# A change to a kernel

A Trainium2 kernel in raw Bass. Each change is traced through the code before it is run; then its result is given, and at the end why.

## The inputs

The reference program's inputs, by name, type and shape:

~~~text
L0_attn_x: float32 [8, 2048, 512]
L0_attn_A: float32 [64, 64]
L0_attn_dt_A: float32 []
L0_attn_B_w: float32 [64, 512]
L0_attn_B_b: float32 [64]
L0_attn_C_w: float32 [64, 512]
L0_attn_C_b: float32 [64]
L0_attn_D_w: float32 [512, 64]
L0_attn_D_b: float32 [512]
L0_attn_conv_w: float32 [512, 1, 3]
L0_attn_conv_b: float32 [512]
L0_attn_gate_w: float32 [1024, 512]
L0_attn_gate_b: float32 [1024]
L0_attn_ln_in_g: float32 [512]
L0_attn_ln_in_b: float32 [512]
L0_attn_ln_st_g: float32 [64]
L0_attn_ln_st_b: float32 [64]
L0_ffn_W: float32 [512, 512]
L0_ffn_b: float32 [512]
L0_ffn_V_r: float32 [512, 32]
L0_ffn_C: float32 [512, 32]
~~~

## The kernel

This version passes the check below. Parts that the changes do not touch are left out, as marked.

~~~python
from contextlib import ExitStack
import numpy as np
import concourse.bass as bass
from concourse import mybir
ALU = mybir.AluOpType
ACT = mybir.ActivationFunctionType
F32 = mybir.dt.float32
I32 = mybir.dt.int32
AX_X = mybir.AxisListType.X
P = 128
B = 8
T = 2048
H = 512
S = 64
R = 32
KH = H // P
CT = 64
NC = T // CT
TOK = B * CT
NJ = TOK // P
BJ = B // NJ
EPS = 1e-5
SQUARINGS = 20
WIDE = S + 1
TERMS = 12
NQ = 4
QT = CT // NQ
PAIRS = CT // 2
CR, CE, CD, CM, CM2, SLOT = 0, 1, 2, 2 + S, 2 + 2 * S, 2 + 3 * S
OUT = [f"out{j}" for j in range(NJ)]
D_IN = [f"d_in{q}" for q in range(NQ)]
W_IN = [f"w_in{q}" for q in range(NQ)]
VEC = ["ln_g", "ln_b", "conv_w0", "conv_w1", "conv_w2", "conv_b", "gate_b", "in_gate_b", "ffn_b"]
SMALL = {"A": (0, S), "AT": (S, S), "st_g": (2 * S, 1), "st_b": (2 * S + 1, 1), "C_b": (2 * S + 2, 1),
         "dt": (2 * S + 3, 1), "pow": (2 * S + 4, SQUARINGS), "inv": (2 * S + 4 + SQUARINGS, SQUARINGS)}
SMALL_W = 2 * S + 4 + 2 * SQUARINGS
T_USERS = [("z", k, "A") for k in range(KH)] + [("wr", 0, "C")] + [("x", k, "A") for k in range(KH)] \
    + [("o", j, "C") for j in range(NJ)] + [("d", h, "A") for h in range(2)]
M_USERS = [("ffn", m, "F", "abca"[m]) for m in range(KH)] + [("conv", k, "A", "de"[k % 2]) for k in range(KH)] \
    + [("ssm", m, "C", "bceb"[m]) for m in range(KH)] + [("ig", m, "A", "decd"[m]) for m in range(KH)] \
    + [("b", 0, "A", "e")] + [("gate", m, "F", "abca"[m]) for m in range(KH)] + [("c", 0, "A", "b")]
PE_Z = (0, 0, 3, 3)
PE_FFN = (1, 2, 4, 5) + tuple(range(6, 18))
PE_W = range(9, 13)
PE_X = (18, 18, 21, 21)
PE_SSM = (19, 20, 22, 23)
PE_IG = range(24, 40)
PE_O = range(30, 46)
PE_B = range(40, 44)
PE_GATE = range(44, 60)
PE_D = (46, 50, 54, 58)
PE_C = range(60, 64)
V_CONV = (3, 4, 5, 6, 7, 8, 9, 10, 11, 12, 13, 14, 17, 18, 19, 20)
V_YS = (15, 16)
V_SG = (21, 22, 23, 24, 25, 26, 27, 28)
V_XG = (29, 30, 33, 34, 37, 38, 41, 42)
V_ADD = (35, 36, 39, 40, 43, 44, 47, 48)
V_G = (49, 50, 53, 54, 57, 58, 61, 62)
POOL_LN = range(33, 46)
PE_GATE_LAST = range(30, 46)
V_G_LAST = (37, 38, 41, 42, 49, 50, 53, 54)
PE_HALO = (0, 0, 1, 1)
PE_Z0 = (2, 2, 3, 3)
PE_WPRIME = (4, 5, 10, 11)
DVE_WPRIME = (9, 10, 12, 13)
DVE_CONV = (4, 5, 6, 7)
PE_IG0 = (8, 8, 9, 9, 10, 10, 11, 11, 12, 12, 13, 13, 14, 14, 15, 15)
PE_X0 = (10, 10, 12, 12)
DVE_XG0 = (11, 13, 15, 17)
DVE_STATS2 = (14, 15, 16, 17)
PE_B0 = (14, 16, 17, 18)
PE_C0 = (17, 18, 19, 19)
def build(nc, x, ident_d, gateT_d, WT_d, VT_d, CrT_d, BT_d, CwT_d, DT_d, vec_d, small_d, Bb_d, out):
    with ExitStack() as ctx:
        def sb(name, shape, dt=F32):
            return ctx.enter_context(nc.sbuf_tensor(name, shape, dt))
        def sem(name):
            return ctx.enter_context(nc.semaphore(name))
        ident = sb("ident", [P, P])
        gateT = sb("gateT", [P, KH, 2 * H])
        WT = sb("WT", [P, KH, H])
        BT = sb("BT", [P, KH, P])
        CwT = sb("CwT", [P, KH, P])
        DT = sb("DT", [P, H])
# ... lines 85 to 94 left out
        AC = sb("AC", [S, S])
        MT = sb("MT", [S, S])
# ... lines 97 to 100 left out
        xa = sb("xa", [P, NJ, H])
# ... lines 102 to 112 left out
        xg = sb("xg", [P, KH, TOK])
        G = [sb(f"G{p}", [P, KH, TOK]) for p in range(2)]
        cT = [sb(f"cT{p}", [S, TOK]) for p in range(2)]
# ... lines 116 to 118 left out
        wtok = sb("wtok", [P, NQ, CD + S])
        wr = sb("wr", [P, NQ, P])
        ys = sb("ys", [P, TOK])
# ... lines 122 to 128 left out
        banks = [ctx.enter_context(nc.psum_tensor(f"bank{n}", [P, TOK], F32)) for n in range(8)]
        scanP = banks[0]
        tbank = {}
        for n, (what, k, _) in enumerate(T_USERS):
            tbank[what, k] = banks[1 + n % 2]
        mbank = {(what, k): banks[{"a": 3, "b": 4, "c": 7, "d": 5, "e": 6}[bank]] for what, k, _, bank in M_USERS}
        cbank = [mbank["conv", k] for k in range(KH)]
        wbank = [banks[3 + k % 2] for k in range(KH)]
        names = """held consts bt_in gate_in weights_in halo_in xa_in xc_in dve_cleared pool_cleared pe_setup dve_setup halo_zeroed wprime_mm wprime_done bt_steps
            p_ready r_ready w_ready q_ready wT_ready rest_ready a_ready
            stats_done mv_done mean_done var_done ln_done z_done zfill y_done halo_y t1_done conv_half xnorm_done xn_done xfill xnT_done
            ig_mm igs_done xg_done b_mm dT_done dfill dtok_done c_mm cT_done
            ffn_mm silu_done gate_mm gates_done g_done
            wr_done wrfill sn_done ys_done ssm_mm sg_done ofill o_done""".split() + OUT + D_IN + W_IN
        s = {n: sem(n) for n in names}
        vcol = {n: i for i, n in enumerate(VEC)}
        def v_(name, k):
            return vec[:, vcol[name], k:k + 1]
        def sm(name):
            a, w = SMALL[name]
            return small[:, a:a + w]
        def released(user, i):
            what, k = user
            return {
                "z": lambda: ("y_done", KH, i + 2, k + 1),
                "x": lambda: ("xnT_done", KH, i + 1, k + 1),
                "wr": lambda: ("ys_done", 1, i, 0),
                "o": lambda: ("o_done", NJ, i - 1, k + 1),
                "ffn": lambda: ("silu_done", KH, i, k + 1),
                "gate": lambda: ("g_done", KH, i, k + 1),
                "ssm": lambda: ("sg_done", KH, i - 1, k + 1),
                "ig": lambda: ("xg_done", KH, i + 1, k + 1),
                "conv": lambda: ("xnorm_done", KH, i + 1, k + 1),
                "b": lambda: ("dT_done", 1, i + 1, 1),
                "d": lambda: ("dtok_done", 2, i + 1, k + 1),
                "c": lambda: ("cT_done", 1, i + 1, 1),
            }[what]()
        def parts_of(i, middle):
            if middle:
                return "AFC"
            return {-2: "z", -1: "A", 0: "AF", NC - 1: "FC", NC: "C"}.get(i, "AFC" if 0 < i < NC else "")
        def wait_for(eng, name, per, n, k):
            v = n * per + k
            if isinstance(v, int) and v <= 0:
                return
            eng.wait_ge(s[name], v)
        def wait_ln(eng, n, k):
            if n >= 0:
                wait_for(eng, "ln_done", LN_OPS, n, k - (LN_OPS - LN_Z if n > 0 else 0))
        def hold(eng):
            eng.sem_inc(s["held"], 1)
        def wait_bank(eng, users, what, k, i, middle):
            n = [u[:2] for u in users].index((what, k))
            bank_of = tbank if users is T_USERS else mbank
            back, at = 0, n
            while back < 4:
                at -= 1
                if at < 0:
                    at, back = len(users) - 1, back + 1
                same = bank_of[users[at][:2]] is bank_of[what, k]
                parts = parts_of(i if middle else i - back, middle)
                here = users[at][2] in parts or (parts == "z" and users[at][0] == "z")
                if same and here:
                    wait_for(eng, *released(users[at][:2], i - back))
                    return
        block = ctx.enter_context(nc.Block())
        @block.sync
        def _(sp):
            def load_x(dst, c, name):
                for b in range(B):
                    p0 = CT * (b % BJ)
                    sp.dma_start(dst[p0:p0 + CT, b // BJ, :], x[b, bass.ds(c * CT, CT), :]).then_inc(s[name], 16)
            for dst, src in [(small[:], small_d), (ident[:], ident_d), (vec[:], vec_d), (Bb[:], Bb_d)]:
                sp.dma_start(dst, src).then_inc(s["consts"], 16)
            for b in range(B):
                p0 = CT * (b % BJ)
                ends = x[b, :, :].rearrange("(m r) h -> m r h", r=CT)[:, 0:CT:CT - 1, :]
                sp.dma_start(xc[p0:p0 + CT, b // BJ, :], ends).then_inc(s["halo_in"], 16)
            by_rows = lambda a: a.rearrange("(k p) n -> p k n", p=P)
            sp.wait_ge(s["dve_cleared"], 1)
            sp.dma_start(BT[:, :, 0:S], by_rows(BT_d)).then_inc(s["bt_in"], 16)
            for dst, src in [(VT[:], VT_d), (CrT[:], CrT_d), (WT[:], by_rows(WT_d))]:
                sp.dma_start(dst, src).then_inc(s["weights_in"], 16)
            sp.dma_start(gateT[:], by_rows(gateT_d)).then_inc(s["gate_in"], 16)
            for dst, src in [(CwT[:, :, 0:S], by_rows(CwT_d)), (DT[0:WIDE, :], DT_d)]:
                sp.dma_start(dst, src).then_inc(s["gate_in"], 16)
            def send_d(c, q):
                if isinstance(c, int) and c == 0:
                    sp.wait_ge(s["pool_cleared"], 3)
                wait_for(sp, "dtok_done", 2, c, q // 2 + 1)
                hold(sp)
                wait_for(sp, W_IN[q], 16, c, 0)
                hold(sp)
                wait_for(sp, "w_ready", CT, c, 2 if q == NQ - 1 else QT * (q + 1) + 2 - CT)
                sp.dma_start(dw[0:B, QT * q:QT * q + QT, CD:SLOT],
                             dtok[:, q, :]).then_inc(s[D_IN[q]], 16)
            def send_w(c, q):
                wait_for(sp, "r_ready", CT, c, QT * q + QT)
                hold(sp)
                wait_for(sp, "wr_done", NQ, c, 0)
                sp.dma_start(wtok[:, q, :],
                             dw[0:B, QT * q:QT * q + QT, 0:CD + S]).then_inc(s[W_IN[q]], 16)
            def prefetch_xa(c):
                wait_for(sp, "xn_done", NJ, c, 0)
                hold(sp)
                load_x(xa, c, "xa_in")
            def reload_x(c):
                wait_for(sp, "z_done", NJ, c, NJ)
                hold(sp)
                wait_for(sp, "o_done", NJ, c, 0)
                hold(sp)
                load_x(xc, c, "xc_in")
            def send_out(c, j):
                wait_for(sp, "o_done", NJ, c, j + 1)
                hold(sp)
                for h in range(BJ):
                    sp.dma_start(out[BJ * j + h, bass.ds(c * CT, CT), :],
                                 o[CT * h:CT * h + CT, j, :]).then_inc(s[OUT[j]], 16)
            prefetch_xa(1)
            for q in range(NQ - 1):
                send_d(0, q)
            def iteration(i, parts, middle):
                if "C" in parts:
                    send_w(i - 1, NQ - 1)
                    reload_x(i - 1)
                if "F" in parts:
                    send_d(i, NQ - 1)
                if "A" in parts and (middle or i + 2 < NC):
                    prefetch_xa(i + 2)
                if "F" in parts:
                    send_w(i, 0)
                    send_w(i, 1)
                if "C" in parts:
                    for j in range(NJ):
                        send_out(i - 1, j)
                if "F" in parts:
                    send_w(i, 2)
                if "A" in parts:
                    for q in range(NQ - 1):
                        send_d(i + 1, q)
            iteration(0, "ASF", False)
            iteration(1, "ASFC", False)
            for i in range(2, NC - 2):
                iteration(i, "ASFC", True)
            iteration(NC - 2, "AFC", False)
            iteration(NC - 1, "FC", False)
            iteration(NC, "C", False)
            for name in OUT:
                sp.wait_ge(s[name], 16 * BJ * NC)
        @block.gpsimd
        def _(pool):
            nc.gpsimd.memset(minus_half[:], -0.5).then_inc(s["pool_cleared"], 1)
            nc.gpsimd.memset(dw[:, :, CD:CM], 0.0).then_inc(s["pool_cleared"], 1)
            pool.wait_ge(s["pool_cleared"], 2)
            nc.gpsimd.memset(dw[0:B, CT - 1, CR:CR + 1], -1.0)
            nc.gpsimd.memset(dw[0:B, :, CE:CE + 1], (S * EPS) ** 0.5).then_inc(s["pool_cleared"], 1)
            pool.wait_ge(s["dve_cleared"], 1)
            def step(i, t):
                wait_for(pool, "q_ready", CT, i, t + 1)
                nc.gpsimd.tensor_tensor(dw[0:B, t, CR:CR + 1], q[:], minus_half[0:B, 0:1],
                                        ALU.pow).then_inc(s["r_ready"], 1)
            def ln_op(n, k):
# ... lines 291 to 295 left out
                if k == 0:
                    if n < 3:
                        wait_for(pool, "mv_done", NJ, n, NJ)
                    else:
                        wait_for(pool, "var_done", NJ, n - 3, NJ)
                    wait_for(pool, "xn_done", NJ, n - 1, 0)
                wait_ln(pool, n, k)
                if k == 3:
# ... lines 304 to 324 left out
            for n in range(3):
                for k in range(LN_OPS if n else LN_Z):
                    ln_op(n, k)
            def iteration(i, parts):
                for t in range(CT):
                    if "F" in parts:
                        step(i, t)
                    if "S" in parts:
                        for k in range(LN_OPS):
                            if POOL_LN[k] == t:
                                ln_op(i + 3, k)
            iteration(0, "ASF")
            iteration(1, "ASFC")
            for i in range(2, NC - 2):
                iteration(i, "ASFC")
            iteration(NC - 2, "AFC")
            iteration(NC - 1, "FC")
            iteration(NC, "C")
        @block.scalar
        def _(act):
            a_ = nc.scalar.activation
            def normalise_z(n, src=xa):
                wait_ln(act, n, LN_Z)
                wait_for(act, "xfill", KH, n - 1, 0)
                for j in range(NJ):
                    a_(z[:, j, :], src[:, j, :], ACT.Identity, bias=ln[:, 6, j:j + 1],
                       scale=ln[:, 4, j:j + 1]).then_inc(s["z_done"], 1)
            def normalise_x(c, tiles):
                if tiles[0] == 0:
                    wait_ln(act, c + 1, LN_OPS)
                    wait_for(act, "zfill", KH, c + 1, KH)
                for j in tiles:
                    a_(z[:, j, :], xa[:, j, :], ACT.Identity, bias=ln[:, 5, j:j + 1],
                       scale=ln[:, 2, j:j + 1]).then_inc(s["xn_done"], 1)
            def row_means(n):
                wait_for(act, "xa_in", 16 * B, n, 0)
                wait_ln(act, n - 1, 3)
                wait_for(act, "var_done", NJ, n - 3, 0)
                for j in range(NJ):
                    wait_for(act, "mean_done", NJ, n - 3, j)
                    a_(unused[:], xa[:, j, :], ACT.Copy, scale=-1.0 / H,
                       accum_out=sums[:, 0, j:j + 1]).then_inc(s["mean_done"], 1)
            def row_vars(n):
                for j in range(NJ):
                    wait_for(act, "mean_done", NJ, n - 3, NJ)
                    wait_for(act, "var_done", NJ, n - 3, j)
                    a_(unused[:], xa[:, j, :], ACT.Square, bias=sums[:, 0, j:j + 1],
                       accum_out=sums[:, 1, j:j + 1]).then_inc(s["var_done"], 1)
            def make_y(c, k):
                wait_for(act, "zfill", KH, c + 1, k + 1)
                wait_for(act, "xnorm_done", KH, c - 1, k + 1)
                a_(y[:, k, :, 1:CT + 1], tbank["z", k][:].rearrange("p (b t) -> p b t", b=B),
                   ACT.Identity, bias=v_("ln_b", k), scale=v_("ln_g", k)).then_inc(s["y_done"], 1)
            def copy_halo(c):
                wait_for(act, "xnorm_done", KH, c, 0)
                nc.scalar.copy(y[:, :, :, 0:CT + 2:CT + 1],
                               halo[:, :, :, bass.ds(2 * c, 2, 3)]
                               ).then_inc(s["halo_y"], 1)
            def centre_tap(c, k):
                wait_for(act, "y_done", KH, c + 1, k + 1)
                if k == 0:
                    wait_for(act, "xg_done", KH, c, 0)
                elif k == 1:
                    wait_for(act, "dT_done", 1, c, 0)
                else:
                    wait_for(act, "xnorm_done", KH, c, k - 1)
                a_(cbank[k][:].rearrange("p (b t) -> p b t", b=B), y[:, k, :, 1:CT + 1],
                   ACT.Identity, bias=v_("conv_b", k), scale=v_("conv_w1", k)).then_inc(s["t1_done"], 1)
            def copy_xnT(c, k):
                wait_for(act, "xfill", KH, c, k + 1)
                wait_for(act, "ffn_mm", KH, c, 0)
                nc.scalar.copy(xnT[:, k, :], tbank["x", k][:]).then_inc(s["xnT_done"], 1)
            def input_gate(c, m):
                wait_for(act, "ig_mm", KH, c, m + 1)
                a_(mbank["ig", m][:], mbank["ig", m][:], ACT.Tanh, scale=0.5,
                   bias=v_("in_gate_b", m)).then_inc(s["igs_done"], 1)
            def copy_c(c, p):
                wait_for(act, "c_mm", 1, c, 1)
                wait_for(act, "ys_done", 1, c - 1, 0)
                a_(cT[p][:], mbank["c", 0][0:S, :], ACT.Identity, bias=sm("C_b"), scale=0.5).then_inc(s["cT_done"], 1)
            def copy_dT(c):
                wait_for(act, "b_mm", 1, c, 1)
                a_(dT[:].rearrange("p (q b t) -> p b q t", q=NQ, b=B),
                   mbank["b", 0][:].rearrange("p (b q t) -> p b q t", q=NQ, b=B),
                   ACT.Identity, bias=dbias[:]).then_inc(s["dT_done"], 1)
            def copy_dtok(c, h):
                wait_for(act, "dfill", 2, c, h + 1)
                for q in range(2 * h, 2 * h + 2):
                    wait_for(act, D_IN[q], 16, c, 0)
                nc.scalar.copy(dtok[:, 2 * h:2 * h + 2, :],
                               tbank["d", h][:, 0:6 * S].rearrange("p (q e) -> p q e", q=2)
                               ).then_inc(s["dtok_done"], 1)
            def ffn_silu(c, m, p):
                wait_for(act, "ffn_mm", KH, c, m + 1)
                if m == 0:
                    wait_for(act, "sg_done", KH, c - 1, 0)
                a_(G[p][:, m, :], mbank["ffn", m][:], ACT.Silu, bias=v_("ffn_b", m)).then_inc(s["silu_done"], 1)
            def gate_tanh(c, m):
                wait_for(act, "gate_mm", KH, c, m + 1)
                a_(mbank["gate", m][:], mbank["gate", m][:], ACT.Tanh, scale=0.5,
                   bias=v_("gate_b", m)).then_inc(s["gates_done"], 1)
            def state_normalise(c):
                wait_for(act, "wrfill", 1, c, 0)
                for q in range(NQ):
                    wait_for(act, W_IN[q], 16, c, 16)
                    a_(wr[:, q, 0:S], wtok[:, q, CD:CD + S], ACT.Copy,
                       scale=wtok[:, q, CR:CR + 1]).then_inc(s["wr_done"], 1)
            def state_affine(c):
                wait_for(act, "wrfill", 1, c, 1)
                bank = tbank["wr", 0][0:S, :]
                a_(bank, bank, ACT.Identity, bias=sm("st_b"), scale=sm("st_g")).then_inc(s["sn_done"], 1)
            for b in range(B):
                p0 = CT * (b % BJ)
                act.dma_start(xa[p0:p0 + CT, b // BJ, :], x[b, 0:CT, :]).then_inc(s["xa_in"], 16)
            act.wait_ge(s["dve_cleared"], 1)
            a_(o[0:1, 0, 0:1], ones[0:1, 0:1], ACT.Silu)
# ... lines 441 to 443 left out
            for k in range(KH):
                act.wait_ge(s["zfill"], k + 1)
                a_(halo[:, k, :, 1:2 * NC + 1], tbank["z", k][:].rearrange("p (b m) -> p b m", b=B), ACT.Identity,
                   bias=v_("ln_b", k), scale=v_("ln_g", k)).then_inc(s["y_done"], 1)
            normalise_z(1)
            def first_taps(c):
                for k in range(2):
                    make_y(c, k)
                for k in range(2):
                    centre_tap(c, k)
# ... lines 454 to 473 left out
            def iteration(i, p, parts):
                A, F, C = ("A" in parts), ("F" in parts), ("C" in parts)
                if A:
                    copy_halo(i + 1)
                    first_taps(i + 1)
                    make_y(i + 1, 2)
                if F:
                    ffn_silu(i, 0, p)
                if A:
                    make_y(i + 1, 3)
                if C:
                    state_normalise(i - 1)
                if A:
                    normalise_x(i + 1, (0, 1))
                    centre_tap(i + 1, 2)
                    normalise_x(i + 1, (2, 3))
                if F:
                    ffn_silu(i, 1, p)
                if A:
                    centre_tap(i + 1, 3)
                if C:
                    state_affine(i - 1)
                if F:
                    ffn_silu(i, 2, p)
                    ffn_silu(i, 3, p)
                if A:
                    for k in range(KH):
                        copy_xnT(i + 1, k)
                    if "S" in parts:
                        row_means(i + 3)
                    input_gate(i + 1, 0)
                    if "S" in parts:
                        row_vars(i + 3)
                    for m in range(1, KH):
                        input_gate(i + 1, m)
                    copy_dT(i + 1)
                if F:
                    gate_tanh(i, 0)
                if A:
                    copy_dtok(i + 1, 0)
                if F:
                    gate_tanh(i, 1)
                if F:
                    gate_tanh(i, 2)
                if A:
                    copy_dtok(i + 1, 1)
                if "S" in parts:
                    normalise_z(i + 3)
                if F:
                    gate_tanh(i, 3)
                if A:
                    copy_c(i + 1, 1 - p)
            iteration(0, 0, "ASF")
            iteration(1, 1, "ASFC")
            for i in range(2, NC - 2):
                iteration(i, i % 2, "ASFC")
            iteration(NC - 2, 0, "AFC")
            iteration(NC - 1, 1, "FC")
            iteration(NC, 0, "C")
        @block.vector
        def _(dve):
            done = [0]
            def link(ins):
                done[0] += 1
                ins.then_inc(s["dve_setup"], 1)
                dve.wait_ge(s["dve_setup"], done[0])
            V = nc.vector
            V.memset(ones[:], 1.0)
            V.memset(wT[:], 0.0)
            V.memset(Mscan[:], 0.0)
            V.memset(Dcat[:], 0.0)
# ... lines 545 to 551 left out
            for k in range(KH):
                V.memset(halo[:, k, :, 0:2 * NC + 2:2 * NC + 1], 0.0).then_inc(s["halo_zeroed"], 1)
            dve.wait_ge(s["consts"], 16 * 4)
            dve.wait_ge(s["dve_cleared"], 1)
            V.memset(ys[S:WIDE, :], 0.5)
            def half_stats(n, src, j, h):
                if j == 0 and h == 0:
                    wait_for(dve, "mv_done", NJ, n, 0)
                V.bn_stats(stats[:, j, h, :], src[:, j, H // 2 * h:H // 2 * (h + 1)]).then_inc(s["stats_done"], 1)
            def bn_stats(n, j, h):
                if j == 0 and h == 0:
                    wait_for(dve, "xa_in", 16 * B, n, 0)
                half_stats(n, xa, j, h)
            def aggregate(n):
                wait_for(dve, "stats_done", 2 * NJ, n, 2 * NJ)
                wait_ln(dve, n - 1, 3)
                hold(dve)
                for j in range(NJ):
                    V.bn_aggr(mv[:, j, :], stats[:, j, :, :].rearrange("p h e -> p (h e)")).then_inc(s["mv_done"], 1)
            TH, HH = TOK // 2, H // 2
            def left_tap(c, k, h):
                if h == 0:
                    wait_for(dve, "t1_done", KH, c, k + 1)
                if k == 0 and h == 0:
                    wait_for(dve, "halo_y", 1, c, 1)
                rows = slice(B // 2 * h, B // 2 * (h + 1))
                bank = cbank[k][:, TH * h:TH * (h + 1)].rearrange("p (b t) -> p b t", b=B // 2)
                V.scalar_tensor_tensor(out=bank, in0=y[:, k, rows, 0:CT], scalar=v_("conv_w0", k), in1=bank,
                                       op0=ALU.mult, op1=ALU.add).then_inc(s["conv_half"], 1)
            def right_tap(c, k, h, p):
                wait_for(dve, "conv_half", 2 * KH, c, 2 * k + h + 1)
                rows = slice(B // 2 * h, B // 2 * (h + 1))
                bank = cbank[k][:, TH * h:TH * (h + 1)].rearrange("p (b t) -> p b t", b=B // 2)
                ins = V.scalar_tensor_tensor(out=xnorm[p][:, k, TH * h:TH * (h + 1)].rearrange("p (b t) -> p b t", b=B // 2),
                                             in0=y[:, k, rows, 2:CT + 2], scalar=v_("conv_w2", k), in1=bank,
                                             op0=ALU.mult, op1=ALU.add)
                if h:
                    ins.then_inc(s["xnorm_done"], 1)
            def gated_x(c, m, h, p):
                if h == 0:
                    wait_for(dve, "igs_done", KH, c, m + 1)
                if m == 0 and h == 0:
                    wait_for(dve, "b_mm", 1, c, 0)
                    wait_for(dve, "xnorm_done", KH, c, KH)
                part = slice(TH * h, TH * (h + 1))
                ins = V.scalar_tensor_tensor(out=xg[:, m, part], in0=mbank["ig", m][:, part], scalar=1.0,
                                             in1=xnorm[p][:, m, part], op0=ALU.add, op1=ALU.mult)
                if h:
                    ins.then_inc(s["xg_done"], 1)
            def gated_silu(c, m, h, p):
                if h == 0:
                    wait_for(dve, "gates_done", KH, c, m + 1)
                    wait_for(dve, "silu_done", KH, c, m + 1)
                part = slice(TH * h, TH * (h + 1))
                ins = V.scalar_tensor_tensor(out=G[p][:, m, part], in0=mbank["gate", m][:, part], scalar=1.0,
                                             in1=G[p][:, m, part], op0=ALU.add, op1=ALU.mult)
                if h:
                    ins.then_inc(s["g_done"], 1)
            def state_times_c(c, h, p):
                if h == 0:
                    wait_for(dve, "sn_done", 1, c, 1)
                    wait_for(dve, "cT_done", 1, c, 1)
                    wait_for(dve, "ssm_mm", KH, c, 0)
                rows = slice(B // 2 * h, B // 2 * (h + 1))
                by_time = lambda a: a.rearrange("p (b q t) -> p b q t", b=B, q=NQ)[:, rows]
                ins = V.tensor_tensor(by_time(ys[0:S, :]),
                                      tbank["wr", 0][0:S, :].rearrange("p (q b t) -> p b q t", b=B, q=NQ)[:, rows],
                                      by_time(cT[p][:]), ALU.mult)
                if h:
                    ins.then_inc(s["ys_done"], 1)
            def gated_ssm(c, m, h, p):
                if h == 0:
                    wait_for(dve, "ssm_mm", KH, c, m + 1)
                if m == 0 and h == 0:
                    wait_for(dve, "g_done", KH, c, KH)
                    wait_for(dve, "ofill", NJ, c, 0)
                part = slice(TH * h, TH * (h + 1))
                ins = V.tensor_tensor(sgT[:, m, part], mbank["ssm", m][:, part], G[p][:, m, part], ALU.mult)
                if h:
                    ins.then_inc(s["sg_done"], 1)
            def add_x(c, j, h):
                if h == 0:
                    wait_for(dve, "ofill", NJ, c, j + 1)
                    wait_for(dve, OUT[j], 16 * BJ, c, 0)
                if j == 0 and h == 0:
                    wait_for(dve, "xc_in", 16 * B, c, 16 * B)
                part = slice(HH * h, HH * (h + 1))
                ins = V.tensor_tensor(o[:, j, part], tbank["o", j][:, part], xc[:, j, part], ALU.add)
                if h:
                    ins.then_inc(s["o_done"], 1)
            def square_sum(i, t):
                wait_for(dve, "w_ready", CT, i, t + 1)
                w_eps = dw[0:B, t, CE:CD + S]
                V.scalar_tensor_tensor(out=wq[:], in0=w_eps, scalar=1.0 / S, in1=w_eps, op0=ALU.mult, op1=ALU.mult,
                                       accum_out=q[:]).then_inc(s["q_ready"], 1)
            def even_step(i, t):
                before = (t - 1) % CT
                r = dw[0:B, before, CR:CR + 1]
                if i == 0 and t == 0:
                    wait_for(dve, D_IN[0], 16, i, 16)
                wait_for(dve, "r_ready", CT, i, t)
                wait_for(dve, "a_ready", PAIRS, i, t // 2)
                V.scalar_tensor_tensor(out=dw[0:B, t, CD:CM], in0=dw[0:B, before, CM:CM2], scalar=r,
                                       in1=dw[0:B, t, CD:CM], op0=ALU.mult, op1=ALU.add).then_inc(s["w_ready"], 1)
                square_sum(i, t)
                wait_for(dve, "p_ready", PAIRS, i, t // 2 + 1)
# ... lines 658 to 660 left out
            def odd_step(i, t):
# ... lines 662 to 665 left out
                V.scalar_tensor_tensor(out=dw[0:B, t, CD:CM], in0=dw[0:B, before, CM:CM2], scalar=r,
                                       in1=dw[0:B, t, CD:CM], op0=ALU.mult, op1=ALU.add).then_inc(s["w_ready"], 1)
                square_sum(i, t)
                V.transpose(wT[0:32, 0:S], dw[:, t, CD:CM]).then_inc(s["wT_ready"], 1)
                V.scalar_tensor_tensor(out=dw[0:B, t, CM:CM2], in0=dw[0:B, before, CM2:SLOT], scalar=r,
                                       in1=dw[0:B, t, CM:CM2], op0=ALU.mult, op1=ALU.add).then_inc(s["a_ready"], 1)
                if t % QT == QT - 1:
                    of, q = divmod(i * NQ + t // QT + 1, NQ)
                    if of < NC:
                        wait_for(dve, D_IN[q], 16, of, 16)
            link(V.tensor_scalar(st_b_wide[:], st_b_wide[:], sm("st_b"), None, ALU.mult))
            link(V.tensor_reduce(absrow[0:1, 7:8], Bb[:], AX_X, ALU.add))
# ... lines 678 to 700 left out
            for n in range(TERMS, 0, -1):
# ... lines 702 to 704 left out
                for first, stage, src in ((0, 0, xc), (NJ, 1, xa)):
                    piece = TERMS - n - first
                    if piece == 0:
                        dve.wait_ge(*((s["xa_in"], 16 * B) if stage else (s["halo_in"], 16 * B)))
                    if piece in range(NJ):
                        half_stats(stage, src, piece, 0)
# ... lines 711 to 715 left out
            for n in range(SQUARINGS):
# ... lines 717 to 733 left out
                if n in DVE_WPRIME:
                    k = DVE_WPRIME.index(n)
                    dve.wait_ge(s["wprime_mm"], k + 1)
                    V.tensor_tensor(WT[:, k, :], WT[:, k, :], wbank[k][:], ALU.add).then_inc(s["wprime_done"], 1)
                if n in DVE_CONV:
                    for h in range(2):
# ... lines 740 to 753 left out
            link(V.tensor_scalar(Dcat[0:S, S:2 * S], AC[:], sm("st_g"), None, ALU.mult))
# ... lines 755 to 766 left out
            def iteration(i, p, parts):
                A, F, C = ("A" in parts), ("F" in parts), ("C" in parts)
                gate_at = V_G if A else V_G_LAST
                for t in range(CT):
                    if F:
                        (odd_step if t % 2 else even_step)(i, t)
                    if A:
                        if t in V_CONV:
                            k, part = divmod(V_CONV.index(t), 4)
                            if part < 2:
                                left_tap(i + 1, k, part)
                            else:
                                right_tap(i + 1, k, part - 2, 1 - p)
                        if t in V_XG:
                            gated_x(i + 1, *divmod(V_XG.index(t), 2), 1 - p)
                    if F:
                        if t in gate_at:
                            gated_silu(i, *divmod(gate_at.index(t), 2), p)
                    if C:
                        if t in V_YS:
                            state_times_c(i - 1, V_YS.index(t), 1 - p)
                        if t in V_SG:
                            gated_ssm(i - 1, *divmod(V_SG.index(t), 2), 1 - p)
                        if t in V_ADD:
                            add_x(i - 1, *divmod(V_ADD.index(t), 2))
            iteration(0, 0, "ASF")
            iteration(1, 1, "ASFC")
            for i in range(2, NC - 2):
                iteration(i, i % 2, "ASFC")
            iteration(NC - 2, 0, "AFC")
            iteration(NC - 1, 1, "FC")
            iteration(NC, 0, "C")
        @block.tensor
        def _(pe):
            mm = nc.tensor.matmul
            tp = nc.tensor.transpose
            def fill_z(c, k, i, middle):
                wait_for(pe, "z_done", NJ, c + 1, NJ)
                wait_bank(pe, T_USERS, "z", k, i, middle)
                for j in range(NJ):
                    ins = tp(tbank["z", k][:, P * j:P * j + P], z[:, j, P * k:P * k + P], ident[:])
                ins.then_inc(s["zfill"], 1)
            def fill_x(c, k, i, middle):
                wait_for(pe, "xn_done", NJ, c, NJ)
                wait_bank(pe, T_USERS, "x", k, i, middle)
                for j in range(NJ):
                    ins = tp(tbank["x", k][:, P * j:P * j + P], z[:, j, P * k:P * k + P], ident[:])
                ins.then_inc(s["xfill"], 1)
            def fill_w(c, j, i, middle):
                if j == 0:
                    wait_for(pe, "wr_done", NQ, c, NQ)
                    wait_bank(pe, T_USERS, "wr", 0, i, middle)
                    hold(pe)
                ins = tp(tbank["wr", 0][:, P * j:P * j + P], wr[:, j, :], ident[:])
                if j == NJ - 1:
                    ins.then_inc(s["wrfill"], 1)
            def fill_o(c, j, m, i, middle):
                if m == 0:
                    wait_for(pe, "sg_done", KH, c, KH)
                    wait_bank(pe, T_USERS, "o", j, i, middle)
                ins = tp(tbank["o", j][:, P * m:P * m + P], sgT[:, m, P * j:P * j + P], ident[:])
                if m == KH - 1:
                    ins.then_inc(s["ofill"], 1)
            def fill_d(c, q, i, middle):
                if q == 0:
                    wait_for(pe, "dT_done", 1, c, 1)
                if q % 2 == 0:
                    wait_bank(pe, T_USERS, "d", q // 2, i, middle)
                    hold(pe)
                ins = mm(tbank["d", q // 2][:, 3 * S * (q % 2):3 * S * (q % 2 + 1)],
                         dT[:, P * q:P * q + P], Dcat[:],
                         start=True, stop=True)
                if q % 2:
                    ins.then_inc(s["dfill"], 1)
            def ffn(c, m, k, i, middle):
                if k == 0:
                    wait_for(pe, "xnT_done", KH, c, KH)
                    wait_bank(pe, M_USERS, "ffn", m, i, middle)
                ins = mm(mbank["ffn", m][:], WT[:, k, P * m:P * m + P], xnT[:, k, :],
                         start=(k == 0), stop=(k == KH - 1))
                if k == KH - 1:
                    ins.then_inc(s["ffn_mm"], 1)
            def gate(c, m, k, p, i, middle):
                if k == 0:
                    wait_bank(pe, M_USERS, "gate", m, i, middle)
                ins = mm(mbank["gate", m][:], gateT[:, k, P * m:P * m + P], xnorm[p][:, k, :],
                         start=(k == 0), stop=(k == KH - 1))
                if k == KH - 1:
                    ins.then_inc(s["gate_mm"], 1)
            def in_gate(c, m, k, p, i, middle):
                if k == 0:
                    wait_for(pe, "xnorm_done", KH, c, KH)
                    wait_bank(pe, M_USERS, "ig", m, i, middle)
                ins = mm(mbank["ig", m][:], gateT[:, k, H + P * m:H + P * m + P], xnorm[p][:, k, :],
                         start=(k == 0), stop=(k == KH - 1))
                if k == KH - 1:
                    ins.then_inc(s["ig_mm"], 1)
            def b_proj(c, k, i, middle):
                if k == 0:
                    wait_bank(pe, M_USERS, "b", 0, i, middle)
                wait_for(pe, "xg_done", KH, c, k + 1)
                ins = mm(mbank["b", 0][:], BT[:, k, :], xg[:, k, :], start=(k == 0), stop=(k == KH - 1))
                if k == KH - 1:
                    ins.then_inc(s["b_mm"], 1)
            def c_proj(c, k, p, i, middle):
                if k == 0:
                    wait_bank(pe, M_USERS, "c", 0, i, middle)
                ins = mm(mbank["c", 0][:], CwT[:, k, :], xnorm[p][:, k, :],
                         start=(k == 0), stop=(k == KH - 1))
                if k == KH - 1:
                    ins.then_inc(s["c_mm"], 1)
            def ssm(c, m, i, middle):
                if m == 0:
                    wait_for(pe, "ys_done", 1, c, 1)
                wait_bank(pe, M_USERS, "ssm", m, i, middle)
                mm(mbank["ssm", m][:], DT[:, P * m:P * m + P], ys[:],
                   start=True, stop=True).then_inc(s["ssm_mm"], 1)
            def look_ahead(i, u):
                wait_for(pe, "wT_ready", PAIRS, i, u + 1)
                hold(pe)
                mm(scanP[0:WIDE, 0:2 * S], wT[:, 0:WIDE], Mscan[:, 0, :], start=True, stop=False)
                mm(scanP[0:WIDE, 0:2 * S], wT[:, 32:32 + WIDE], Mscan[:, 1, :], start=False, stop=True
                   ).then_inc(s["p_ready"], 1)
            pe.wait_ge(s["consts"], 16 * 4)
            pe.wait_ge(s["dve_setup"], SETUP_VEC + 2)
            tp(scanP[0:1, 0:S], absrow[:, 0:1], ident[0:S, 0:S]).then_inc(s["pe_setup"], 1)
            pe.wait_ge(s["dve_setup"], SETUP_VEC + 3)
            mm(scanP[0:S, 0:1], ones[0:1, 0:S], absrow[0:1, 1:2], start=True, stop=True
               ).then_inc(s["pe_setup"], 1)
            for n in range(TERMS):
# ... lines 897 to 899 left out
            pe.wait_ge(s["dve_setup"], SETUP_SERIES + TERMS)
            tp(scanP[0:S, 0:S], XX[:, 0, :], ident[0:S, 0:S]).then_inc(s["pe_setup"], 1)
            for n in range(SQUARINGS):
                pe.wait_ge(s["dve_setup"], SETUP_SERIES + TERMS + 1 + n)
# ... lines 904 to 937 left out
            M = Dcat[0:S, S:2 * S]
# ... lines 939 to 941 left out
            mm(scanP[0:S, 2 * S:2 * S + B], AC[:], st_b_wide[:, 0:B], start=True, stop=True)
            mm(scanP[0:B, 3 * S:4 * S], st_b_wide[:, 0:B], AC[:], start=True, stop=True).then_inc(s["pe_setup"], 1)
            pe.wait_ge(s["dve_setup"], SETUP_M + 4)
            mm(scanP[0:S, 4 * S:5 * S], MT[:], M, start=True, stop=True).then_inc(s["pe_setup"], 1)
            pe.wait_ge(s["dve_setup"], SETUP_M + 5)
            mm(scanP[0:B, 0:2 * S], vT[:], Dcat[0:S, S:], start=True, stop=True).then_inc(s["p_ready"], 1)
            for h in range(2):
                ins = mm(scanP[0:32, 4 * S + 2 * S * h:6 * S + 2 * S * h], MT[:, 32 * h:32 * h + 32], Dcat[0:S, S:3 * S],
# ... lines 950 to 954 left out
            def iteration(i, p, parts, middle):
                A, F, C = ("A" in parts), ("F" in parts), ("C" in parts)
                gate_at = PE_GATE if A else PE_GATE_LAST
                for t in range(CT):
                    if F:
                        if t > 0 and t % 2 == 0:
                            look_ahead(i, t // 2 - 1)
                        if t == 0 and (middle or i > 0):
                            look_ahead(i - 1, PAIRS - 1)
                        if t in PE_FFN:
                            ffn(i, *divmod(PE_FFN.index(t), KH), i, middle)
                    if C:
                        if t in PE_W:
                            fill_w(i - 1, PE_W.index(t), i, middle)
                        if t in PE_SSM:
                            ssm(i - 1, PE_SSM.index(t), i, middle)
                    if A:
                        for k in range(KH):
                            if PE_Z[k] == t:
                                fill_z(i + 1, k, i, middle)
                            if PE_X[k] == t:
                                fill_x(i + 1, k, i, middle)
                    if F and t in gate_at:
                        m, k = divmod(gate_at.index(t), KH)
                        gate(i, m, k, p, i, middle)
                    if C and t in PE_O:
                        fill_o(i - 1, *divmod(PE_O.index(t), KH), i, middle)
                    if A:
                        if t in PE_IG:
                            in_gate(i + 1, *divmod(PE_IG.index(t), KH), 1 - p, i, middle)
                        if t in PE_B:
                            b_proj(i + 1, PE_B.index(t), i, middle)
                        if t in PE_D:
                            fill_d(i + 1, PE_D.index(t), i, middle)
                        if t in PE_C:
                            c_proj(i + 1, PE_C.index(t), 1 - p, i, middle)
            iteration(0, 0, "ASF", False)
            iteration(1, 1, "ASFC", False)
            for i in range(2, NC - 2):
                iteration(i, i % 2, "ASFC", True)
            iteration(NC - 2, 0, "AFC", False)
            iteration(NC - 1, 1, "FC", False)
            iteration(NC, 0, "C", False)
LN_OPS = 13
LN_Z = 8
SETUP_VEC = 7
SETUP_SERIES = SETUP_VEC + 11
SETUP_M = SETUP_SERIES + TERMS + 1 + SQUARINGS + 4
SETUP_END = SETUP_M + 6
SQ_END = 3 + TERMS + SQUARINGS
def kernel(**inputs):
    import concourse.bacc as _bacc
    from concourse.bass_utils import run_bass_kernel_spmd as _run
    a = {k: np.asarray(v) for k, v in inputs.items()}
    at = {k[len("L0_attn_"):]: v for k, v in a.items() if k.startswith("L0_attn_")}
    blocks = lambda v: v.reshape(KH, P).T
    conv = at["conv_w"].reshape(H, 3)
    parts = {"ln_g": at["ln_in_g"], "ln_b": at["ln_in_b"], "conv_w0": conv[:, 0], "conv_w1": conv[:, 1],
             "conv_w2": conv[:, 2], "conv_b": at["conv_b"], "gate_b": at["gate_b"][:H],
             "in_gate_b": at["gate_b"][H:], "ffn_b": a["L0_ffn_b"]}
# ... lines 1015 to 1020 left out
        np.broadcast_to(powers, (S, SQUARINGS)), np.broadcast_to(halves, (S, SQUARINGS))], axis=1)
# ... lines 1022 to 1028 left out
    for name, v in arrays.items():
        v = np.ascontiguousarray(v)
        held[f"in_{name}"] = v
        args.append(nc.dram_tensor(f"in_{name}", v.shape, mybir.dt.from_np(v.dtype), kind="ExternalInput").ap())
    out = nc.dram_tensor("out_0", (B, T, H), F32, kind="ExternalOutput").ap()
# ... lines 1034 to 1037 left out
~~~

## The check

Each version is built for the chip and then run in the instruction-level simulator with its race detector on. The run must end, and the outputs must be finite and agree with the reference within bounds. A version can fail by a data race, a semaphore race, a deadlock, NaN or inf, wrong values, a read of memory that it has not written, or a refusal by the build. The simulator fills memory that was never written with NaN and refuses most reads of bytes that still belong to an earlier tile.

## Change 1, to the kernel above

~~~diff
--- before.py
+++ after.py
@@ -57,8 +57,15 @@
 V_ADD = (35, 36, 39, 40, 43, 44, 47, 48)
 V_G = (49, 50, 53, 54, 57, 58, 61, 62)
 POOL_LN = range(33, 46)
-PE_GATE_LAST = range(30, 46)
-V_G_LAST = (37, 38, 41, 42, 49, 50, 53, 54)
+PE_GATE_LAST = range(25, 41)
+V_G_LAST = (30, 31, 34, 37, 38, 41, 42, 45)
+LAST = NC - 1
+PE_W_LAST = (42, 43, 53)
+PE_SSM_LAST = (48, 50, 57)
+PE_O_LAST = (52, 54, 61)
+V_YS_LAST = (46, 49, 56)
+V_SG_LAST = (50, 51, 52, 53, 59, 60)
+V_ADD_LAST = (54, 55, 57, 58, 62, 63)
 PE_HALO = (0, 0, 1, 1)
 PE_Z0 = (2, 2, 3, 3)
 PE_WPRIME = (4, 5, 10, 11)
@@ -139,7 +146,8 @@
             stats_done mv_done mean_done var_done ln_done z_done zfill y_done halo_y t1_done conv_half xnorm_done xn_done xfill xnT_done
             ig_mm igs_done xg_done b_mm dT_done dfill dtok_done c_mm cT_done
             ffn_mm silu_done gate_mm gates_done g_done
-            wr_done wrfill sn_done ys_done ssm_mm sg_done ofill o_done""".split() + OUT + D_IN + W_IN
+            wr_done wrfill sn_done ys_done ssm_mm sg_done ofill o_done
+            last_x last_wr last_wT last_sn last_ys last_ssm last_sg last_o last_add last_out""".split() + OUT + D_IN + W_IN
         s = {n: sem(n) for n in names}
         vcol = {n: i for i, n in enumerate(VEC)}
         def v_(name, k):
@@ -191,6 +199,13 @@
                 if same and here:
                     wait_for(eng, *released(users[at][:2], i - back))
                     return
+        def quarter(a, q):
+            return a.rearrange("p (b q t) -> p q b t", b=B, q=NQ)[:, q]
+        def of_rows(a):
+            return a.rearrange("p (b t) -> p b t", b=B)
+        last_w, last_p = banks[5], LAST % 2
+        last_ssm = [banks[6 + q % 2] for q in range(NQ)]
+        last_o = [banks[1 + q % 2] for q in range(NQ)]
         block = ctx.enter_context(nc.Block())
         @block.sync
         def _(sp):
@@ -244,6 +259,17 @@
                 for h in range(BJ):
                     sp.dma_start(out[BJ * j + h, bass.ds(c * CT, CT), :],
                                  o[CT * h:CT * h + CT, j, :]).then_inc(s[OUT[j]], 16)
+            def load_last_x():
+                wait_for(sp, "xn_done", NJ, LAST, NJ)
+                hold(sp)
+                for q in range(NQ):
+                    sp.dma_start(xa[:, q, :], x[:, CT * LAST + QT * q:CT * LAST + QT * (q + 1), :]
+                                 ).then_inc(s["last_x"], 16)
+            def send_last(q):
+                wait_for(sp, "last_add", 2, q, 2)
+                hold(sp)
+                sp.dma_start(out[:, CT * LAST + QT * q:CT * LAST + QT * (q + 1), :], z[:, q, :]
+                             ).then_inc(s["last_out"], 16)
             prefetch_xa(1)
             for q in range(NQ - 1):
                 send_d(0, q)
@@ -255,6 +281,8 @@
                     send_d(i, NQ - 1)
                 if "A" in parts and (middle or i + 2 < NC):
                     prefetch_xa(i + 2)
+                if i == LAST:
+                    load_last_x()
                 if "F" in parts:
                     send_w(i, 0)
                     send_w(i, 1)
@@ -272,9 +300,14 @@
                 iteration(i, "ASFC", True)
             iteration(NC - 2, "AFC", False)
             iteration(NC - 1, "FC", False)
-            iteration(NC, "C", False)
+            send_last(0)
+            send_last(1)
+            send_w(LAST, NQ - 1)
+            send_last(2)
+            send_last(3)
             for name in OUT:
-                sp.wait_ge(s[name], 16 * BJ * NC)
+                sp.wait_ge(s[name], 16 * BJ * LAST)
+            sp.wait_ge(s["last_out"], 16 * NQ)
         @block.gpsimd
         def _(pool):
             nc.gpsimd.memset(minus_half[:], -0.5).then_inc(s["pool_cleared"], 1)
@@ -339,7 +372,6 @@
                 iteration(i, "ASFC")
             iteration(NC - 2, "AFC")
             iteration(NC - 1, "FC")
-            iteration(NC, "C")
         @block.scalar
         def _(act):
             a_ = nc.scalar.activation
@@ -515,10 +547,10 @@
                     gate_tanh(i, 1)
                 if F:
                     gate_tanh(i, 2)
+                if "S" in parts:
+                    normalise_z(i + 3)
                 if A:
                     copy_dtok(i + 1, 1)
-                if "S" in parts:
-                    normalise_z(i + 3)
                 if F:
                     gate_tanh(i, 3)
                 if A:
@@ -529,7 +561,15 @@
                 iteration(i, i % 2, "ASFC")
             iteration(NC - 2, 0, "AFC")
             iteration(NC - 1, 1, "FC")
-            iteration(NC, 0, "C")
+            for q in range(NQ):
+                if q == 0:
+                    wait_for(act, "wrfill", 1, LAST, 0)
+                wait_for(act, W_IN[q], 16, LAST, 16)
+                a_(wr[:, q, 0:S], wtok[:, q, CD:CD + S], ACT.Copy,
+                   scale=wtok[:, q, CR:CR + 1]).then_inc(s["last_wr"], 1)
+                wait_for(act, "last_wT", 1, q, 1)
+                bank = last_w[0:S, P * q:P * (q + 1)]
+                a_(bank, bank, ACT.Identity, bias=sm("st_b"), scale=sm("st_g")).then_inc(s["last_sn"], 1)
         @block.vector
         def _(dve):
             done = [0]
@@ -639,6 +679,32 @@
                 ins = V.tensor_tensor(o[:, j, part], tbank["o", j][:, part], xc[:, j, part], ALU.add)
                 if h:
                     ins.then_inc(s["o_done"], 1)
+            def last_states(q):
+                wait_for(dve, "last_sn", 1, q, 1)
+                if q == 0:
+                    wait_for(dve, "cT_done", 1, LAST, 1)
+                    wait_for(dve, "ssm_mm", KH, LAST, 0)
+                V.tensor_tensor(of_rows(ys[0:S, P * q:P * (q + 1)]), of_rows(last_w[0:S, P * q:P * (q + 1)]),
+                                quarter(cT[last_p][:], q), ALU.mult).then_inc(s["last_ys"], 1)
+            def last_gated(q, h):
+                if h == 0:
+                    wait_for(dve, "last_ssm", 1, q, 1)
+                    if q == 0:
+                        wait_for(dve, "g_done", KH, LAST, KH)
+                        wait_for(dve, "b_mm", 1, LAST, 1)
+                for m in range(2 * h, 2 * h + 2):
+                    ins = V.tensor_tensor(of_rows(xg[:, m, P * q:P * (q + 1)]),
+                                          of_rows(last_ssm[q][:, P * m:P * (m + 1)]),
+                                          quarter(G[last_p][:, m, :], q), ALU.mult)
+                ins.then_inc(s["last_sg"], 1)
+            def last_sum(q, h):
+                if h == 0:
+                    wait_for(dve, "last_o", 1, q, 1)
+                    if q == 0:
+                        dve.wait_ge(s["last_x"], 16 * NQ)
+                        wait_for(dve, "xfill", KH, LAST, KH)
+                part = slice(HH * h, HH * (h + 1))
+                V.tensor_tensor(z[:, q, part], last_o[q][:, part], xa[:, q, part], ALU.add).then_inc(s["last_add"], 1)
             def square_sum(i, t):
                 wait_for(dve, "w_ready", CT, i, t + 1)
                 w_eps = dw[0:B, t, CE:CD + S]
@@ -789,13 +855,24 @@
                             gated_ssm(i - 1, *divmod(V_SG.index(t), 2), 1 - p)
                         if t in V_ADD:
                             add_x(i - 1, *divmod(V_ADD.index(t), 2))
+                    if i == LAST:
+                        if t in V_YS_LAST:
+                            last_states(V_YS_LAST.index(t))
+                        if t in V_SG_LAST:
+                            last_gated(*divmod(V_SG_LAST.index(t), 2))
+                        if t in V_ADD_LAST:
+                            last_sum(*divmod(V_ADD_LAST.index(t), 2))
             iteration(0, 0, "ASF")
             iteration(1, 1, "ASFC")
             for i in range(2, NC - 2):
                 iteration(i, i % 2, "ASFC")
             iteration(NC - 2, 0, "AFC")
             iteration(NC - 1, 1, "FC")
-            iteration(NC, 0, "C")
+            last_states(3)
+            for h in range(2):
+                last_gated(3, h)
+            for h in range(2):
+                last_sum(3, h)
         @block.tensor
         def _(pe):
             mm = nc.tensor.matmul
@@ -881,6 +958,31 @@
                 wait_bank(pe, M_USERS, "ssm", m, i, middle)
                 mm(mbank["ssm", m][:], DT[:, P * m:P * m + P], ys[:],
                    start=True, stop=True).then_inc(s["ssm_mm"], 1)
+            def last_fill_w(q):
+                wait_for(pe, "last_wr", 1, q, 1)
+                if q == 0:
+                    wait_for(pe, "xg_done", KH, LAST, KH)
+                tp(last_w[:, P * q:P * (q + 1)], wr[:, q, :], ident[:]).then_inc(s["last_wT"], 1)
+            def last_mm(q):
+                wait_for(pe, "last_ys", 1, q, 1)
+                if q < 2:
+                    wait_for(pe, "sg_done", KH, LAST, 0)
+                    wait_for(pe, "g_done", KH, LAST, KH)
+                else:
+                    wait_for(pe, "last_sg", 2, q - 2, 2)
+                for m in range(KH):
+                    ins = mm(last_ssm[q][:, P * m:P * (m + 1)], DT[:, P * m:P * (m + 1)], ys[:, P * q:P * (q + 1)],
+                             start=True, stop=True)
+                ins.then_inc(s["last_ssm"], 1)
+            def last_fill_o(q):
+                wait_for(pe, "last_sg", 2, q, 2)
+                if q < 2:
+                    wait_for(pe, "o_done", NJ, LAST, 0)
+                else:
+                    wait_for(pe, "last_add", 2, q - 2, 2)
+                for m in range(KH):
+                    ins = tp(last_o[q][:, P * m:P * (m + 1)], xg[:, m, P * q:P * (q + 1)], ident[:])
+                ins.then_inc(s["last_o"], 1)
             def look_ahead(i, u):
                 wait_for(pe, "wT_ready", PAIRS, i, u + 1)
                 hold(pe)
@@ -977,6 +1079,13 @@
                     if F and t in gate_at:
                         m, k = divmod(gate_at.index(t), KH)
                         gate(i, m, k, p, i, middle)
+                    if i == LAST:
+                        if t in PE_W_LAST:
+                            last_fill_w(PE_W_LAST.index(t))
+                        if t in PE_SSM_LAST:
+                            last_mm(PE_SSM_LAST.index(t))
+                        if t in PE_O_LAST:
+                            last_fill_o(PE_O_LAST.index(t))
                     if C and t in PE_O:
                         fill_o(i - 1, *divmod(PE_O.index(t), KH), i, middle)
                     if A:
@@ -994,7 +1103,9 @@
                 iteration(i, i % 2, "ASFC", True)
             iteration(NC - 2, 0, "AFC", False)
             iteration(NC - 1, 1, "FC", False)
-            iteration(NC, 0, "C", False)
+            last_fill_w(3)
+            last_mm(3)
+            last_fill_o(3)
 LN_OPS = 13
 LN_Z = 8
 SETUP_VEC = 7
~~~

### Trace

1. Hunks in order.
- Constants: gate slots for the last iteration move to `range(25, 41)` and `V_G_LAST` moves earlier; new slot tables serve chunk LAST=31.
- Ten `last_*` semaphores are added.
- Helpers `quarter` and `of_rows` are added. `last_w` is bank 5, `last_ssm` is banks 6,7,6,7 and `last_o` is banks 1,2,1,2.
- sync: `load_last_x` writes xa and `send_last` reads z. Iteration NC is replaced, and the OUT wait falls to 16*2*31.
- gpsimd: `iteration(NC, "C")` is removed (empty).
- scalar: `normalise_z(i + 3)` moves ahead of `copy_dtok(i + 1, 1)`. A tail loop covers wr quarters and affines in bank 5.
- vector: `last_states`, `last_gated` and `last_sum` write ys, xg and z.
- tensor: `last_fill_w`, `last_mm` and `last_fill_o` are added.

2. Can the moved `normalise_z` stall the scan? At i=5 it handles n=8 and waits for xfill >= 28 (chunks 0..6) and for ln operations that Pool issues at t=33..40. Those follow scan steps of iteration 5, none of which needs `copy_dtok(6, 1)`. fill_d at PE t=54 fills d0 or d1 and waits for dT, which is earlier. The z overwrite stays behind xfill. ln_op is partly left out, but its order is untouched. At i=0 and i=29 the same holds. This closes.

3. Gates at i=31. Each gate m occupies PE t=25+4m..28+4m.
- Gate 0, bank 3, waits for silu_done of ffn 3.
- Gate 1, bank 4 at t=29, waits for sg_done 124, whose last half is DVE t=28.
- Gate 2, bank 7, waits for sg_done 122.
- Gate 3, bank 3 at t=37, waits for g_done 125 from DVE t=31.
- The DVE gates at 30, 34, 38 and 42 follow matmuls ending at 28, 32, 36 and 40.

Since DVE step t needs look_ahead at PE step t, PE may wait on DVE up to its own step. No cycle appears.

4. Is there a cycle in the last chunk's schedule? PE 42 fills quarter 0 after last_wr 1, and PE 43 fills quarter 1 after last_wr 2. DVE states run at 46 and 49, and PE matmuls at 48 and 50. DVE gating is at 50,51 and 52,53, PE output transposes at 52 and 54, and DVE sums at 54,55 and 57,58. Quarter 2 goes PE 53, DVE 56, PE 57, DVE 59,60, PE 61, DVE 62,63. Quarter 3 is the tail. On SP, `send_w(31, 2)` comes after the four outputs of chunk 30, which end at DVE 48; PE 53 needs its result later. `send_last(1)` needs last_add 4 from DVE 58, then `send_w(LAST, 3)` needs r_ready 2048, which nothing after it blocks. No deadlock.

5. SBUF reuse.
- xa: `wait_for(sp, "xn_done", NJ, LAST, NJ)` is 128, after ACT's last xa reader. The reader of the new data waits for last_x 64, all four DMAs.
- z: last_sum waits for xfill 128, the last transpose reading z.
- xg: `b_mm` 32 closes the last matmul reading it.
- ys: `ssm_mm` 124 closes chunk 30's reads, and each quarter is separate.
- wr: wrfill 31 closes.
- wtok: wr_done 124 closes, and each quarter is loaded once afterwards.

6. Layout and parity. wtok partition is b*16+t, so the transposed column is (b t). `quarter(cT[last_p][:], q)` turns (b q t) into (b t) for that q, and G matches. last_p=1 equals the 1-p of iteration 30 and the p of iteration 31. x and out are cut by QT rows over b, again b*16+t. DMAs of [8,16,512] against [128,512] are paired as in `send_w`, with equal element counts. last_gated and last_sum take one PSUM tensor each, which the Trainium skill's PSUM page allows for VectorE. Values come out right.

7. Banks 6, 7, 1 and 2. Bank 6 was last read for ssm 2 of chunk 30; sg_done 124 covers it. Bank 7 held gate 2; g_done 128 covers it. Quarters 2 and 3 wait for last_sg 2 and 4. Banks 1 and 2 wait for o_done 124, then last_add 2 and 4. The earlier d banks were covered by wr and o waits on PE. All ordered at bank level.

8. Bank 5 holds all four quarters. First entry: xg_done 128 frees ig 3. PE fill of quarter 1 against ACT's affine of quarter 0: last_wr 2 is raised by an ACT instruction after the affine in ACT's strict FIFO. PE fill 1 (t=43) against DVE's `last_states(0)` (t=46): even_step is partly left out, but its printed `p_ready` wait asks for look_ahead at PE 46, after 43. PE fill 2 (t=53) follows look_ahead at 52, which waits for DVE 51, past the read of quarter 1 at 49. Ordered.

9. What orders ACT's affine of quarter 1 against DVE's read of quarter 0? The affine does `a_(bank, bank, ...)` on bank 5 columns 128..255, partitions 0..63, after last_wT 2. The read takes columns 0..127 of the same partitions after `wait_for(dve, "last_sn", 1, q, 1)`, which is last_sn >= 1 and not 2. DVE's other waits before t=46 reach ACT only through gates_done 128 and cT_done 32, both before the affines. p_ready reaches PE 43, which precedes the affine instead of following it. ACT, in turn, waits for nothing from DVE there. So neither precedes the other.

10. Weight of that. The Trainium skill's PSUM page says two different engines on one bank and quadrant collide even at disjoint columns, and asks for semaphores by bank and quadrant. The bytes do not overlap, and in time the affine probably ends around steps 43 to 44, before DVE 46. The protection is slack alone. Quarter 2's affine follows PE 53, hence DVE 51, so it is ordered against the read at 49; the read at 56 waits for last_sn 3. Quarter 3's affine follows PE's tail, after DVE 61. The gap is one pair only.

11. Weighing. Every byte-level reuse, count and layout closes, and no deadlock is found. The sole fault is the unordered ACT write and DVE read in bank 5, quadrants 0 and 1. A detector that orders accesses by bank would report it; one that looks only at bytes or real overlap would let it through. The forecast is a PSUM bank conflict, held with moderate doubt.

Verdict before the run: it fails with a data race (chance of passing: 46 in 100).

### Result

The version failed with a data race.

~~~text
PsumBankConflict: PSUM bank conflict (core 0): DVE READ(bank5) and the earlier Activation WRITE(bank5) both use PSUM bank 5, partitions 0-31, and nothing orders them: the earlier instruction is Activation instruction #1600 and engine DVE is only synchronized with Activation instructions through #1599.
Prior Instruction I-11877 : ACT Activation wait:S[last_wT]>=2 out=[dt.float32@bank5_set+128:[[512, 64], [1, 128]]] in=[dt.float32@bank5_set+128:[[512, 64], [1, 128]], dt.float32@small_set+129:[[172, 64], [1, 1]], dt.float32@small_set+128:[[172, 64], [1, 1]], 0] func=ActivationFunctionType.Identity  update:S[last_sn]++1
Current Instruction I-29469 : DVE TensorTensor wait:S[ssm_mm]>=124 out=[dt.float32@ys_set:[[512, 64], [1, 128]]] in=[dt.float32@bank5_set:[[512, 64], [1, 128]], dt.float32@cT1_set:[[512, 64], [64, 8], [1, 16]]] op=AluOpType.mult  update:S[last_ys]++1
~~~

## Trying a fix

Step 9 found it: Activation #1600, with `last_wT` >= 2, is the affine of quarter 1, and the DVE read is `last_states(0)`, which asks only for `last_sn` >= 1. A repair can put that read after the second affine. Steps 8 and 10 already order the later quarters.

~~~diff
--- before.py
+++ after.py
@@ -681,5 +681,5 @@
                     ins.then_inc(s["o_done"], 1)
             def last_states(q):
-                wait_for(dve, "last_sn", 1, q, 1)
+                wait_for(dve, "last_sn", 1, max(q, 1), 1)
                 if q == 0:
                     wait_for(dve, "cT_done", 1, LAST, 1)
~~~

Quarter 0 now waits for `last_sn` 2, and the other counts stay at 2, 3 and 4. The second affine needs the PE transpose of slot 43 and a `wtok` quarter ready at scan step 32, neither of which waits on DVE slot 46, so no cycle appears. Later affines follow PE slot 53 and the PE tail, behind the reads at 49 and 56. The main risk is a second fault in the new last-chunk code that the first one hid. Chance of passing: 88 in 100.

The patched version passed the check.

The pass confirms that waiting for the second affine before quarter 0's read orders the pair, and the check finds no second fault behind it. Nothing was run on a chip. The patch cures the fault with one needed wait. It gives up only the chance to multiply quarter 0 before quarter 1 is scaled: the `p_ready` wait of slot 46 already put that multiply after PE 43, and so after quarter 1's load and transpose. The last chunk's slots, banks and loads stay as the change set them, and no other printed place needs the mend.

## Why change 1 failed

The Trainium skill's PSUM page gives the deciding rule: accesses of different engines must be ordered by bank and quadrant, even where their columns are disjoint. Before the change, `state_affine` scaled all quarters in one instruction and `state_times_c` waited for it, so no later affine of the same chunk was left.

On a chip the hazard is real. That page measures a ScalarE write against a VectorE read in one bank and quadrant as PSUM_COLLISION with wrong data. Whether these two meet in time is not run.

The trace in hindsight. The forecast was right, by the true cause. Step 9 decided it, with step 8 supplying the bound through PE 43.

Two phrases in step 9 are false. "reach ACT only through gates_done 128 and cT_done 32": DVE also waits for silu_done 128, and `p_ready` through PE 43 reaches the ACT copy that raises last_wr 2. "ACT, in turn, waits for nothing from DVE there": last_wT 2 comes from PE 43, after the look_ahead at 42, hence DVE t=41. None of these paths orders the pair. A phrase in step 2 is also wrong, without effect on the verdict: the `fill_d` of PE t=54 has q=2, so it fills d1 and waits for its bank, while the wait for `dT_done` stands at q=0, PE t=46.

Step 10's "around steps 43 to 44" is a guess, not run. The result settles step 11's doubt: for accesses of different engines to PSUM, the detector orders by bank and quadrant, not by bytes. The pass of the patched version fits step 10's finding that the gap is one pair only.

To carry over. When pieces of data are pipelined through a single PSUM bank, check each engine's access to one piece against every other engine's access to any other piece, by bank and quadrant. A reader's wait for its own piece alone leaves a later piece's access open, unless another chain of waits orders the two.
